# A change to a kernel

A Trainium2 kernel in raw Bass. Each change is traced through the code before it is run; then its result is given, and at the end why.

## The inputs

From the reference program:

~~~python
kernel_name = 'mk_recurrent_d1_jaxref_r8_28b398'
_drawn_inputs = setup_inputs
def setup_inputs(seed: int=0):
    np.random.seed(seed)
    _w = jnp.asarray
    def _L0_attn_setup():
        import jax, jax.numpy as jnp
        import numpy as np
        H = 16
        G = 4
        DIM = 128
        HD = DIM // H // G
        key = jax.random.key(seed)
        k1, k2, k3 = jax.random.split(key, 3)
        x = jax.random.normal(k1, (8, 512, DIM), dtype=jnp.float32)
        w_qkvw = jax.random.normal(k2, (DIM, 4 * DIM), dtype=jnp.float32) * 0.02
        w_out = jax.random.normal(k3, (DIM, DIM), dtype=jnp.float32) * 0.02
        return {'x': x, 'w_qkvw': w_qkvw, 'w_out': w_out}
    _L0_attn_in = _L0_attn_setup()
    def _L0_ffn_setup():
        import jax, jax.numpy as jnp
        import numpy as np
        B, S, D, F, E = (1, 128, 128, 512, 8)
        EPS = 1e-05
        def _sublayer(xs, g, b, W1e, b1e, W2e, b2e):
            mu = jnp.mean(xs, axis=-1, keepdims=True)
            var = jnp.mean(jnp.square(xs - mu), axis=-1, keepdims=True)
            h = (xs - mu) * jax.lax.rsqrt(var + EPS) * g + b
            return xs + jax.nn.relu(h @ W1e.T + b1e) @ W2e.T + b2e
        key = jax.random.key(seed)
        ks = jax.random.split(key, 4)
        x = jax.random.normal(ks[0], (B, S, D), jnp.float32)
        centroids = jax.random.normal(ks[1], (E, D), jnp.float32) * 0.1
        gamma = jnp.ones((E, D), jnp.float32)
        beta = jnp.zeros((E, D), jnp.float32)
        W1 = jax.random.normal(ks[2], (E, F, D), jnp.float32) * 0.02
        b1 = jnp.zeros((E, F), jnp.float32)
        W2 = jax.random.normal(ks[3], (E, D, F), jnp.float32) * 0.02
        b2 = jnp.zeros((E, D), jnp.float32)
        return {'x': x, 'centroids': centroids, 'gamma': gamma, 'beta': beta, 'W1': W1, 'b1': b1, 'W2': W2, 'b2': b2}
    _L0_ffn_in = _L0_ffn_setup()
    _d = {'L0_attn_x': _L0_attn_in['x'], 'L0_attn_w_qkvw': _L0_attn_in['w_qkvw'], 'L0_attn_w_out': _L0_attn_in['w_out'], 'L0_ffn_centroids': _L0_ffn_in['centroids'], 'L0_ffn_gamma': _L0_ffn_in['gamma'], 'L0_ffn_beta': _L0_ffn_in['beta'], 'L0_ffn_W1': _L0_ffn_in['W1'], 'L0_ffn_b1': _L0_ffn_in['b1'], 'L0_ffn_W2': _L0_ffn_in['W2'], 'L0_ffn_b2': _L0_ffn_in['b2']}
    _x0 = _d['L0_attn_x']
    _d['L0_attn_x'] = jax.random.normal(jax.random.fold_in(jax.random.key(seed), 1), (32, 256, 128), dtype=_x0.dtype)
    del _x0
    return _d
def setup_inputs(seed=0):
    import zlib
    import numpy as np
    out = dict(_drawn_inputs(seed))
    spreads = {'L0_ffn_gamma': (1.0, 0.6),
     'L0_ffn_beta': (0.0, 0.8),
     'L0_ffn_b1': (0.0, 0.8),
     'L0_ffn_b2': (0.0, 0.8)}
    factors = {'L0_attn_w_qkvw': 8.0,
     'L0_attn_w_out': 8.0,
     'L0_ffn_centroids': 8.0,
     'L0_ffn_W1': 8.0,
     'L0_ffn_W2': 8.0}
    for name, (base, spread) in spreads.items():
        noise = np.random.default_rng([zlib.crc32(name.encode()), seed]).standard_normal(out[name].shape)
        drawn = base * np.exp(spread * noise) if base else spread * noise
        out[name] = jnp.asarray(drawn.astype(out[name].dtype))
    for name, factor in factors.items():
        out[name] = (out[name] * factor).astype(out[name].dtype)
    return out
~~~

## The kernel

This version passes the check below. Parts that the changes do not touch are left out, as marked.

~~~python
from contextlib import ExitStack
import concourse.bass as bass
from concourse import mybir
F32 = mybir.dt.float32
BF16 = mybir.dt.bfloat16
I32 = mybir.dt.int32
U32 = mybir.dt.uint32
ALU = mybir.AluOpType
ACT = mybir.ActivationFunctionType
AX_X = mybir.AxisListType.X
P = 128
D = 128
B, S = 32, 256
NT = B * S // P
H = 16
NI = 4
NR = 4
C = D // NI
NP = C // 2
SCALE = 2.0 ** -0.5
EPS = 1e-5
E = 8
F = 512
FC = F // P
FT = 72
FTL = FT + 4
W1C = F + FC
GT = 8
NG = NT // GT
NBG = 4
BGT = NT // NBG
HP = NP // 2
N = HP * H
SZ = H * N
NQ = 2 * NI
FFN_BGS = (1, 2)
PER_BG = FT // len(FFN_BGS)
FFN_STEPS = [5, 4] * 4
ZERO_DMAS = -(-FTL * D // SZ)
class Count:
    def __init__(self, sem):
        self.sem, self.n, self.base = sem, 0, 0
    def inc(self, ins):
        ins.then_inc(self.sem, 1)
        self.n += 1
    def wait(self, eng):
        eng.wait_ge(self.sem, self.base + self.n)
    def step(self, eng, ins):
        self.inc(ins)
        self.wait(eng)
    def turn(self, it, per):
        self.start, self.per, self.base = self.n, per, it * per
    def left(self, turns):
        assert self.n - self.start == self.per, (self.n - self.start, self.per)
        self.n, self.base = self.start + turns * self.per, 0
def work_uses(bg, last):
    uses = []
    for q in range(NQ):
        m = q // 2
        if q % 2 == 0 and (m < NI - 1 or not last):
            uses += [(q, "vw", bg * NI + m + 1, j) for j in range(2)]
        if q == 4 and not last:
            uses += [(q, "xT", bg + 1, j) for j in range(4)]
        if q % 2 == 1 and (m < 2 or not last):
            uses += [(q, "qk", bg * NI + m + 2, j) for j in range(2)]
        if q == NQ - 1:
            uses += [(NQ, "oT", bg, j) for j in range(4)]
    return uses
def program(nc, x, w_qkvw, w_out, centroids, gamma, beta, W1, b1, W2, b2, out):
    with ExitStack() as ctx:
        def sb(name, shape, dt=F32):
            return ctx.enter_context(nc.sbuf_tensor(name, shape, dt))
        def sem(name):
            return ctx.enter_context(nc.semaphore(name))
        xs_dram = nc.dram_tensor("xs_dram", [FTL * P, D], F32, kind="Internal").ap()
        y_dram = nc.dram_tensor("y_dram", [FT * P, D], F32, kind="Internal").ap()
        xf = x.rearrange("b s d -> (b s) d")
        outf = out.rearrange("b s d -> (b s) d")
        A = sb("A", [P, SZ])
        Bb = sb("Bb", [P, SZ])
        EXY = sb("EXY", [P, 2, 3, SZ])
        QK = sb("QK", [P, 2, 2, 2, NP, H])
        VW = sb("VW", [P, 2, 2, 2, NP, H])
        x_bg = sb("x_bg", [P, BGT, D])
        xnT = sb("xnT", [P, BGT * P])
        OO = sb("OO", [P, 2 * H * D])
        OJ = sb("OJ", [P, NI, 4 * P])
        O = OO[:, 0:H * D].rearrange("p (h c) -> p h c", h=H)
        OT = OO[:, H * D:]
        xhat = sb("xhat", [P, NT * D])
        s_all = xhat
        WW = sb("WW", [P, E * W1C + E * F])
# ... lines 93 to 100 left out
        wq = sb("wq", [P, NI * NR * C])
        wo = sb("wo", [P, D])
        ident = sb("ident", [P, P])
        perm = sb("perm", [P, P])
        tri = sb("tri", [P, P], BF16)
        onesb = sb("onesb", [P, P], BF16)
        ones = sb("ones", [1, P])
        eps = sb("eps", [P, 1])
        b2row = sb("b2row", [1, E * D])
        small = OO[0:3 * E + E * FC, 3136:3136 + D]
        smallT = sb("smallT", [P, 3 * E + E * FC])
        cT, gT, bT = (smallT[:, E * n:E * n + E] for n in range(3))
        b1T = smallT[:, 3 * E:]
        RS = sb("RS", [P, NT])
        NM = sb("NM", [P, NT])
# ... lines 116 to 142 left out
        bank = [ctx.enter_context(nc.psum_tensor(f"bank{n}", [P, 512], F32)) for n in range(8)]
        work = bank[0:2]
        sums = bank[2:4]
        hT_ps, xsT_ps, y_ps, out_ps = bank[4:8]
        small_in, w_in, wraw_in = sem("small_in"), sem("w_in"), sem("wraw_in")
        x_in = [sem("x_in0"), sem("x_in1")]
        zeroed, scattered, gathered = sem("zeroed"), sem("scattered"), sem("gathered")
        consts, dve_own = sem("consts"), sem("dve_own")
# ... lines 151 to 156 left out
        route_ready, xhat_ready = sem("route_ready"), sem("xhat_ready")
        wT_ps, wT_ready, b1_ps, w1_ready = sem("wT_ps"), sem("wT_ready"), sem("b1_ps"), sem("w1_ready")
        xbg_in, xnb_ready = sem("xbg_in"), sem("xnb_ready")
        filled = {k: sem(k + "_ps") for k in ("qk", "vw", "xT", "oT")}
        ready = {k: sem(k + "_ready") for k in ("qk", "vw", "xT", "oT")}
        s_ready, exp_ready = sem("s_ready"), sem("exp_ready")
        ev0_ready, ev1_ready = sem("ev0_ready"), sem("ev1_ready")
        sum_ready, f_ready = sem("sum_ready"), sem("f_ready")
        proj_ps, proj_ready, oj_in = sem("proj_ps"), sem("proj_ready"), sem("oj_in")
        xs_in = [sem("xs_in0"), sem("xs_in1")]
        w1_in = [sem("w1_in0"), sem("w1_in1")]
# ... lines 168 to 175 left out
        def bgs(eng, body):
            body(0, None)
            with eng.Fori(0, len(FFN_BGS)) as turn:
                body(turn + FFN_BGS[0], turn)
            body(NBG - 1, None)
        def ffn_tiles(turn):
            k, steps = 0, []
            for n in FFN_STEPS:
                steps.append([(turn * PER_BG + k + j, turn * (PER_BG // 2), k + j) for j in range(n)])
                k += n
            return steps
        NF = 4 * D
# ... lines 188 to 191 left out
        def fin_rows(ap, bg, i):
            t0 = i * BGT + bg * 4
            return ap[bass.ds(t0 * P, NF // D * P), :].rearrange("(k p) d -> p k d", p=P)
        @block.sync
        def _(sp):
            def load_x(g, s):
                sp.dma_start(x_st[:, s], xf[bass.ds(g * (GT * P), GT * P), :].rearrange("(k p) d -> p k d", p=P))\
                    .then_inc(x_in[s], 16)
            load_x(0, 0)
            load_x(1, 1)
            sp.dma_start(wq[:, :], w_qkvw).then_inc(w_in, 16)
            sp.dma_start(wo[:, :], w_out).then_inc(w_in, 16)
            sp.dma_start(b2row[:, :], b2.rearrange("(a e) d -> a (e d)", a=1)).then_inc(w_in, 16)
            with sp.Fori(0, NG // 2 - 1) as it:
                for s in range(2):
                    sp.wait_ge(xn_ready, it * 2 + s + 1)
                    load_x(it * 2 + s + 2, s)
            def load_bg(bg):
                for k in range(0, BGT, GT):
                    sp.dma_start(x_bg[:, k:k + GT, :], xf[bass.ds(bg * (BGT * P) + k * P, GT * P), :]
                                 .rearrange("(k p) d -> p k d", p=P)).then_inc(xbg_in, 16)
            load_bg(0)
            def load_xs(k, half, j):
                sp.dma_start(xs[:, j % 2, :], xs_dram[bass.ds(k * P, P), :]).then_inc(xs_in[j % 2], 16)
            def load_w1(k, half, j):
                e = sp.value_load(ids[0:1, bass.ds(k, 1)], min_val=0, max_val=E - 1)
                sp.dma_start(w1slot[:, j % 2, :], W1s[:, bass.ds(e * W1C, W1C)]).then_inc(w1_in[j % 2], 16)
            for s in range(2):
                sp.sem_inc(y_out[s], 16)
                sp.sem_inc(res_out[s], 16)
            def body(bg, turn):
                if turn is None and bg == NBG - 1:
                    return
                sp.wait_ge(filled["xT"], bg * 4 + 4)
                load_bg(bg + 1)
                if turn is None:
                    sp.wait_ge(route_ready, 2)
                    sp.wait_ge(w1_ready, 1)
                    sp.wait_ge(scattered, 16 * NT)
                    for k in range(2):
                        load_xs(k, 0, k)
                        load_w1(k, 0, k)
                    for k in range(2, 4):
                        sp.wait_ge(xsT_full, k - 1)
                        load_xs(k, 0, k)
                    sp.wait_ge(h_ready, FC)
                    load_w1(2, 0, 2)
                    return
                for steps in ffn_tiles(turn):
                    for k, half, j in steps:
                        sp.wait_ge(xsT_full, k + 3)
                        load_xs(k + 4, half, j + 4)
                        sp.wait_ge(h_ready, (k + 2) * FC)
                        load_w1(k + 3, half, j + 3)
                        sp.wait_ge(y_ready, k + 2)
                        sp.dma_start(y_dram[bass.ds(k * P, P), :], ysb[:, j % 2, :]).then_inc(y_out[j % 2], 16)
            bgs(sp, body)
            def load_fin(bg, i):
                sp.dma_start(fin_x[i % 2].rearrange("p (k d) -> p k d", d=D), fin_rows(xf, bg, i))\
                    .then_inc(fx_in[i % 2], 16)
            def store_fin(bg, i):
                sp.wait_ge(res_ready, bg * NI + i + 1)
                sp.dma_start(fin_rows(outf, bg, i), fin_r[i % 2].rearrange("p (k d) -> p k d", d=D))\
                    .then_inc(res_out[i % 2], 16)
            sp.wait_ge(f_ready, NBG * NQ)
            load_fin(0, 0)
            load_fin(0, 1)
# ... lines 259 to 266 left out
            for s in range(2):
                sp.wait_ge(res_out[s], 16 * (1 + NBG * NI // 2))
        @block.gpsimd
        def _(pool):
            own = Count(pool_own)
            own.inc(pool.memset(ident[:, :], 0.0))
            own.inc(pool.memset(tri[:, :], 1.0))
            pool.memset(onesb[:, :], 1.0).then_inc(consts, 1)
            pool.memset(ones[:, :], 1.0).then_inc(consts, 1)
            pool.memset(eps[:, :], EPS).then_inc(consts, 1)
            own.wait(pool)
            pool.affine_select(out=ident[:, :], in_=ident[:, :], compare_op=ALU.not_equal, fill=1.0, base=0,
                               pattern=[[-1, P]], channel_multiplier=1).then_inc(consts, 1)
            pool.wait_ge(consts, 4)
            pool.tensor_copy(perm[:, :].rearrange("p (j m) -> p j m", j=4),
                             ident[:, :].rearrange("p (m j) -> p j m", j=4)).then_inc(consts, 1)
            pool.affine_select(out=tri[:, :], in_=tri[:, :], compare_op=ALU.is_gt, fill=0.0, base=0,
                               pattern=[[1, P]], channel_multiplier=-1).then_inc(consts, 1)
            pool.iota(tile_no[:, :], [[1, FTL]], base=0, channel_multiplier=0,
                      allow_small_or_imprecise_dtypes=True).then_inc(consts, 1)
            own.step(pool, pool.memset(zeros[:, :], 0.0))
            flat_xs = xs_dram.rearrange("(p r) d -> p (r d)", p=P)
            per, at = FTL * D, 0
            while at < per:
                n = min(SZ, per - at)
                pool.dma_start(flat_xs[:, at:at + n], zeros[:, 0:n]).then_inc(zeroed, 16)
                at += n
            pool.wait_ge(zeroed, 16 * ZERO_DMAS)
            pool.wait_ge(route_ready, 1)
            pool.wait_ge(xhat_ready, NG)
            for t in range(NT):
                pool.indirect_dma_start(out=xs_dram, out_offset=bass.IndirectOffsetOnAxis(ap=slot[:, t:t + 1], axis=0),
                                        in_=xhat[:, t * D:(t + 1) * D], in_offset=None).then_inc(scattered, 16)
            def ev1(n, q):
                if q % 2 == 0:
                    pool.wait_ge(ready["vw"], n + 2)
                pool.wait_ge(exp_ready, n + 1)
                if not (isinstance(n, int) and n < 2):
                    pool.wait_ge(sum_ready, n - 1)
                m, p0 = (q // 2) % 2, HP * (q % 2)
                pool.tensor_tensor(
                    EXY[:, q % 2, 2, :].rearrange("p (g r h) -> p g r h", g=H, h=H),
                    EXY[:, q % 2, 0, :].rearrange("p (g r h) -> p g r h", g=H, h=H),
                    VW[:, m, 1, 0, p0:p0 + HP, :].rearrange("p r g -> p g r").unsqueeze(3).broadcast_to([P, H, HP, H]),
                    ALU.mult).then_inc(ev1_ready, 1)
            ev1(0, 0)
            def body(bg, turn):
                last = turn is None and bg == NBG - 1
                for q in range(NQ):
                    if not (last and q == NQ - 1):
                        ev1(bg * NQ + q + 1, (q + 1) % NQ)
                    if last:
                        if q == 0:
                            for s in range(2):
                                pool.wait_ge(y_out[s], 16 * (1 + FT // 2))
                            pool.wait_ge(h_full, FT + 1)
                            for s in range(2):
                                pool.wait_ge(w1_in[s], 16 * ((FT + 4) // 2 - s))
                        for t in range(q * NT // NQ, (q + 1) * NT // NQ):
                            pool.indirect_dma_start(out=f_all[:, t * D:(t + 1) * D], out_offset=None, in_=y_dram,
                                                    in_offset=bass.IndirectOffsetOnAxis(ap=slot[:, t:t + 1], axis=0))\
                                .then_inc(gathered, 16)
            bgs(pool, body)
        @block.scalar
        def _(act):
# ... lines 332 to 336 left out
            act.wait_ge(smallT_ps, 1)
            act.activation(smallT[:, :], work[0][:, 0:3 * E + E * FC], ACT.Copy).then_inc(smallT_ready, 1)
            def group(g, s, first):
                act.wait_ge(var1, g * 2 + 1)
                act.activation(dev[:, :], mv[:, :, 1], ACT.Sqrt, bias=eps[:, 0:1]).then_inc(dev1, 1)
                for j in range(2):
                    act.wait_ge(xnT_ps, g * 2 + j + 1)
                    if j == 0 and not first:
                        act.wait_ge(sc_ps, g)
                    act.activation(xnT_g[:, 512 * j:512 * j + 512], work[j][:, :], ACT.Copy).then_inc(xnT_sb, 1)
                act.wait_ge(var1, g * 2 + 2)
                act.activation(dev[:, :], mv[:, :, 1], ACT.Sqrt, bias=eps[:, 0:1]).then_inc(dev1, 1)
                act.wait_ge(sc_ps, g + 1)
                act.activation(scores[:, bass.ds(g * GT, GT), :].rearrange("p t e -> p (t e)"), out_ps[:, 0:GT * E],
                               ACT.Copy).then_inc(sc_ready, 1)
            act.wait_ge(consts, 7)
            group(0, 0, True)
            group(1, 1, False)
# ... lines 355 to 359 left out
            for u in range(2 * E):
                act.wait_ge(wT_ps, u + 1)
                e = u % E
                dst = W1s[:, e * W1C:e * W1C + F] if u < E else W2s[:, e * F:(e + 1) * F]
                act.activation(dst, work[u % 2][:, :], ACT.Copy).then_inc(wT_ready, 1)
            def normalise(bg):
                act.wait_ge(xbg_in, (bg + 1) * (16 * BGT // GT))
                for k in range(BGT):
                    t = bg * BGT + k
                    ins = act.activation(x_bg[:, k, :], x_bg[:, k, :], ACT.Identity, scale=RS[:, bass.ds(t, 1)],
                                         bias=NM[:, bass.ds(t, 1)])
                ins.then_inc(xnb_ready, 1)
            def evac(kind, n, j, u):
                per = 2 if kind in ("qk", "vw") else 4
                act.wait_ge(filled[kind], n * per + j + 1)
                src = work[u % 2]
                if kind == "xT":
                    if j == 0 and not isinstance(n, int) or isinstance(n, int) and n:
                        act.wait_ge(filled["vw"], n * 2 * NI)
                    tok = xnT[:, :].rearrange("p (h b a) -> p b h a", h=H, a=H)
                    dst = tok[:, 2 * j:2 * j + 2, :, :]
                    src = src[:, :].rearrange("p (b h a) -> p b h a", b=2, h=H)
                elif kind == "oT":
                    if not isinstance(n, int) or n:
                        act.wait_ge(oj_in, n * (16 * NI * 4))
                    dst = OT.rearrange("p (m h a) -> p h m a", h=H, a=4)[:, 4 * j:4 * j + 4, :, :]
                    src = src[:, :].rearrange("p (h m a) -> p h m a", h=4, a=4)
                else:
                    parity = evac.parity
                    if not isinstance(n, int) or n >= 2:
                        act.wait_ge(s_ready if kind == "qk" else f_ready, n * 2 - 2)
                    buf = QK if kind == "qk" else VW
                    hh = H // 2
                    dst = buf[:, parity, :, :, :, hh * j:hh * j + hh].rearrange("p d r c h -> p d (r c) h")
                    src = src[:, :].rearrange("p (h rc d) -> p d rc h", h=hh, d=2)
                act.activation(dst, src, ACT.Copy).then_inc(ready[kind], 1)
            def exp(n, q):
                act.wait_ge(s_ready, n + 1)
                if not (isinstance(n, int) and n < 2):
                    act.wait_ge(sum_ready, n - 1)
                act.activation(EXY[:, q % 2, 0, :], A[:, :], ACT.Exp, scale=SCALE).then_inc(exp_ready, 1)
            def evac_xsT(k, j):
                act.wait_ge(xsT_full, k + 1)
                if not (isinstance(k, int) and k < 2):
                    act.wait_ge(h_full, k - 1)
                act.activation(xsT[:, j % 2, :], xsT_ps[:, 0:P], ACT.Copy).then_inc(xsT_ready, 1)
            def relu(k, j):
                act.wait_ge(h_full, k + 1)
                if not (isinstance(k, int) and k < 2):
                    act.wait_ge(y_full, k)
                for c in range(FC):
                    act.activation(hT[:, j % 2, c, :], hT_ps[:, c * P:(c + 1) * P], ACT.Relu,
                                   bias=w1slot[:, j % 2, F + c:F + c + 1]).then_inc(h_ready, 1)
            def evac_y(k, half, j):
                act.wait_ge(y_full, k + 2)
                act.wait_ge(y_out[j % 2], (half + j // 2 + 1) * 16)
                act.activation(ysb[:, j % 2, :], y_ps[:, 0:D], ACT.Copy).then_inc(y_ready, 1)
            act.sem_inc(y_ready, 1)
            act.sem_inc(proj_ready, 1)
            normalise(0)
            for j in range(4):
                evac("xT", 0, j, j)
            for n, (kind, c) in enumerate((("qk", 0), ("vw", 0), ("qk", 1))):
                for j in range(2):
                    evac.parity = c % 2
                    evac(kind, c, j, 2 * n + j)
            act.wait_ge(wT_ps, 2 * E)
            exp(0, 0)
            exp(1, 1)
            def evac_proj(bg):
                act.wait_ge(scattered, 16 * NT)
                for i in range(NI):
                    w = bg * NI + i
                    act.wait_ge(proj_ps, w + 1)
                    act.activation(s_all[:, bass.ds(w * 512, 512)], out_ps[:, :], ACT.Copy).then_inc(proj_ready, 1)
            def body(bg, turn):
                first, last = turn is None and bg == 0, turn is None and bg == NBG - 1
                uses = work_uses(bg, last)
                ffn = ffn_tiles(turn) if turn is not None else [[]] * NQ
                for q in range(NQ + 1):
                    for u, (qq, kind, n, j) in enumerate(uses):
                        if qq == q:
                            evac.parity = {0: 1, 1: 0, 2: 0, 3: 1, 4: 1, 5: 0, 6: 0, 7: 1}.get(q)
                            evac(kind, n, j, u)
                    if q == NQ:
                        act.wait_ge(ready["oT"], bg * 4 + 4)
                        if not isinstance(bg, int) or bg:
                            act.wait_ge(proj_ps, bg * NI)
                        for i in range(NI):
                            for j in range(4):
                                act.dma_start(OJ[C * j:C * j + C, i, :],
                                              OT[C * i:C * i + C, 4 * P * j:4 * P * (j + 1)]).then_inc(oj_in, 16)
                        if last:
                            evac_proj(bg)
                        break
                    if q == 1 and not first:
                        evac_proj(bg - 1)
                    for k, half, j in ffn[q]:
                        evac_xsT(k + 2, j + 2)
                        relu(k + 1, j + 1)
                        evac_y(k, half, j)
                    if q == 2 and not last:
                        normalise(bg + 1)
                    if not last or q < NQ - 2:
                        exp(bg * NQ + q + 2, q)
                if turn is None and not last:
                    evac_xsT(0, 0)
                    evac_xsT(1, 1)
                    relu(0, 0)
            bgs(act, body)
            with act.Fori(0, NBG) as bg:
                for i in range(NI):
# ... lines 472 to 476 left out
                    ins.then_inc(fxn_ready, 1)
                    act.wait_ge(z_ready, bg * NI + i + 1)
                    act.activation(fin_z[i % 2], fin_z[i % 2], ACT.Silu).then_inc(g_ready, 1)
        @block.tensor
        def _(pe):
            pe.wait_ge(consts, 7)
            pe.wait_ge(small_in, 64)
            rows = 3 * E + E * FC
# ... lines 485 to 508 left out
            pe.matmul(sums[0][:, :], tri[:, :], ohb[:, :], start=True, stop=True)
            pe.matmul(sums[1][:, :], onesb[:, :], ohb[:, :], start=True, stop=True).then_inc(prefix_ps, 1)
            pe.wait_ge(wraw_in, 32)
            pe.wait_ge(xnT_sb, 2 * NG)
# ... lines 513 to 526 left out
            def fill(kind, n, j, u):
                dst = work[u % 2]
                if kind == "xT":
                    if j == 0:
                        pe.wait_ge(xnb_ready, n + 1)
                    for k in range(4):
                        ins = pe.transpose(dst[:, k * P:(k + 1) * P], x_bg[:, 4 * j + k, :], ident[:, :])
                elif kind == "oT":
                    if j == 0:
                        pe.wait_ge(f_ready, n * NQ + NQ)
                    for k in range(4):
                        ins = pe.transpose(dst[:, k * P:(k + 1) * P], O[:, 4 * j + k, :], perm[:, :])
                else:
                    hh, tok = H // 2, xnT[:, :].rearrange("p (h n) -> p h n", h=H)
                    off = fill.i * NR * C + (0 if kind == "qk" else 2 * C)
                    for h in range(hh):
                        ins = pe.matmul(dst[:, h * 2 * C:(h + 1) * 2 * C], tok[:, hh * j + h, :],
                                        wq[:, off:off + 2 * C], start=True, stop=True)
                ins.then_inc(filled[kind], 1)
            def copied(kind, n, j):
                per = 2 if kind in ("qk", "vw") else 4
                pe.wait_ge(ready[kind], n * per + j + 1)
            def sum_keys(n, q):
                pe.wait_ge(ev0_ready, n + 1)
                pe.wait_ge(ev1_ready, n + 1)
                if not (isinstance(n, int) and n < 2):
                    pe.wait_ge(f_ready, n - 1)
                for g in range(H):
                    ins = pe.matmul(sums[q % 2][:, 0:3 * N], ident[:, :], EXY[:, q % 2, :, g * N:(g + 1) * N],
                                    start=(g == 0), stop=(g == H - 1))
                ins.then_inc(sum_ready, 1)
            def ffn_transpose(k, half, j):
                pe.wait_ge(xs_in[j % 2], (half + j // 2 + 1) * 16)
                if not (isinstance(k, int) and k < 1):
                    pe.wait_ge(xsT_ready, k)
                pe.transpose(xsT_ps[:, 0:P], xs[:, j % 2, :], ident[:, :]).then_inc(xsT_full, 1)
            def ffn_up(k, half, j):
                pe.wait_ge(w1_in[j % 2], (half + j // 2 + 1) * 16)
                pe.wait_ge(xsT_ready, k + 1)
                if not (isinstance(k, int) and k < 1):
                    pe.wait_ge(h_ready, k * FC)
                for c in range(FC):
                    ins = pe.matmul(hT_ps[:, c * P:(c + 1) * P], w1slot[:, j % 2, c * P:(c + 1) * P],
                                    xsT[:, j % 2, :], start=True, stop=True)
                ins.then_inc(h_full, 1)
            def ffn_down(k, half, j):
                e = pe.value_load(ids[0:1, bass.ds(k, 1)], min_val=0, max_val=E - 1)
                pe.wait_ge(y_ready, k + 1)
                pe.matmul(y_ps[:, 0:D], ones[:, :], b2row[:, bass.ds(e * D, D)], start=True, stop=False)
                pe.wait_ge(h_ready, (k + 1) * FC)
                for c in range(FC):
                    ins = pe.matmul(y_ps[:, 0:D], hT[:, j % 2, c, :], W2s[:, bass.ds(e * F + c * P, D)],
                                    start=False, stop=(c == FC - 1))
                ins.then_inc(y_full, 1)
            pe.sem_inc(y_full, 1)
            pe.wait_ge(wT_ready, 2 * E)
            pe.wait_ge(w_in, 16 * 3)
            for j in range(4):
                if j >= 2:
                    copied("xT", 0, j - 2)
                fill("xT", 0, j, j)
            copied("xT", 0, 3)
            for n, (kind, c) in enumerate((("qk", 0), ("vw", 0), ("qk", 1))):
                for j in range(2):
                    if n:
                        copied(*(("qk", 0), ("vw", 0))[n - 1], j)
                    fill.i = c % NI
                    fill(kind, c, j, 2 * n + j)
            sum_ready_first = 0
            sum_keys(sum_ready_first, 0)
            def project(bg):
                pe.wait_ge(w1_ready, 1)
                for i in range(NI):
                    w = bg * NI + i
                    pe.wait_ge(oj_in, bg * (16 * NI * 4) + 16 * NI * 4)
                    pe.wait_ge(proj_ready, w + 1)
                    for b in range(4):
                        ins = pe.matmul(out_ps[:, b * D:(b + 1) * D], OJ[:, i, b * P:(b + 1) * P], wo[:, :],
                                        start=True, stop=True)
                    ins.then_inc(proj_ps, 1)
            def body(bg, turn):
                first, last = turn is None and bg == 0, turn is None and bg == NBG - 1
                uses = work_uses(bg, last)
                if isinstance(bg, int) and bg == 0:
                    before = [("qk", 1, 0), ("qk", 1, 1)]
                else:
                    before = [("oT", bg - 1, 2), ("oT", bg - 1, 3)]
                before += [(kind, n, j) for _, kind, n, j in uses]
                ffn = ffn_tiles(turn) if turn is not None else [[]] * NQ
                for q in range(NQ + 1):
                    for u, (qq, kind, n, j) in enumerate(uses):
                        if qq == q:
                            if kind in ("qk", "vw"):
                                fill.i = (q // 2 + (1 if kind == "vw" else 2)) % NI
                                if fill.i == 0 and j == 0:
                                    pe.wait_ge(ready["xT"], bg * 4 + 8)
                            copied(*before[u])
                            fill(kind, n, j, u)
                    if q == NQ:
                        if last:
                            project(bg)
                        break
                    if q == 1 and not first:
                        project(bg - 1)
                    for k, half, j in ffn[q]:
                        ffn_transpose(k + 2, half, j + 2)
                        ffn_up(k + 1, half, j + 1)
                        ffn_down(k, half, j)
                    if not last or q < NQ - 1:
                        sum_keys(bg * NQ + q + 1, q + 1)
                if turn is None and not last:
                    ffn_transpose(0, 0, 0)
                    ffn_transpose(1, 0, 1)
                    ffn_up(0, 0, 0)
            bgs(pe, body)
        @block.vector
        def _(dve):
            own = Count(dve_own)
            def group(g, s, it, first):
                dve.wait_ge(x_in[s], (it + 1) * 16)
                for half in range(2):
# ... lines 648 to 670 left out
                    else:
# ... lines 672 to 674 left out
                        ins.then_inc(xhat_ready, 1)
            dve.wait_ge(consts, 7)
            group(0, 0, 0, True)
            group(1, 1, 0, True)
# ... lines 679 to 737 left out
            def view(t):
                return t.rearrange("p (g r h) -> p g r h", g=H, h=H)
            def keys(t):
                return t.rearrange("p r g -> p g r").unsqueeze(3).broadcast_to([P, H, HP, H])
            def queries(t):
                return t.unsqueeze(1).broadcast_to([P, H, HP, H])
            def scores_of(n, q):
                m, p0 = (q // 2) % 2, HP * (q % 2)
                if q % 2 == 0:
                    dve.wait_ge(ready["qk"], n + 2)
                if not (isinstance(n, int) and n == 0):
                    dve.wait_ge(exp_ready, n)
                for d, dst in ((0, A), (1, Bb)):
                    ins = dve.tensor_tensor(view(dst[:, :]), queries(QK[:, m, d, 0, p0:p0 + HP, :]),
                                            keys(QK[:, m, d, 1, p0:p0 + HP, :]), ALU.mult)
                own.step(dve, ins)
                own.step(dve, dve.tensor_tensor(A[:, :], A[:, :], Bb[:, :], ALU.add))
                half, src = SZ // 2, A
                while half >= N:
                    own.step(dve, dve.tensor_tensor(Bb[:, 0:half], src[:, 0:half], src[:, half:2 * half], ALU.max))
                    half, src = half // 2, Bb
                dve.tensor_tensor(A[:, :].rearrange("p (g n) -> p g n", g=H), A[:, :].rearrange("p (g n) -> p g n", g=H),
                                  Bb[:, 0:N].unsqueeze(1).broadcast_to([P, H, N]), ALU.subtract).then_inc(s_ready, 1)
            def ev0(n, q):
                m, p0 = (q // 2) % 2, HP * (q % 2)
                if q % 2 == 0:
                    dve.wait_ge(ready["vw"], n + 2)
                dve.wait_ge(exp_ready, n + 1)
                if not (isinstance(n, int) and n < 2):
                    dve.wait_ge(sum_ready, n - 1)
                dve.tensor_tensor(view(EXY[:, q % 2, 1, :]), view(EXY[:, q % 2, 0, :]),
                                  keys(VW[:, m, 0, 0, p0:p0 + HP, :]), ALU.mult).then_inc(ev0_ready, 1)
            def finish(bg, q):
                n = bg * NQ + q
                i, m, p0 = q // 2, (q // 2) % 2, HP * (q % 2)
                dve.wait_ge(sum_ready, n + 1)
                bank_ = sums[q % 2]
                own.step(dve, dve.reciprocal(rden[:, :], bank_[:, 0:N]))
                own.step(dve, dve.tensor_tensor(osb[:, :, :], bank_[:, N:3 * N].rearrange("p (d n) -> p d n", d=2),
                                                rden[:, :].unsqueeze(1).broadcast_to([P, 2, N]), ALU.mult))
                if q == 0 and not isinstance(bg, int) or q == 0 and bg:
                    dve.wait_ge(filled["oT"], bg * 4)
                dst = O[:, :, i * C + 2 * p0:i * C + 2 * p0 + 2 * HP].rearrange("p h (r d) -> p d r h", d=2)
                dve.tensor_tensor(dst, osb[:, :, :].rearrange("p d (r h) -> p d r h", h=H),
                                  VW[:, m, :, 1, p0:p0 + HP, :], ALU.mult).then_inc(f_ready, 1)
            dve.wait_ge(zeroed, 16 * ZERO_DMAS)
            scores_of(0, 0)
            scores_of(1, 1)
            ev0(0, 0)
            def body(bg, turn):
                last = turn is None and bg == NBG - 1
                for q in range(NQ):
                    if not last or q < NQ - 2:
                        scores_of(bg * NQ + q + 2, (q + 2) % NQ)
                    if not last or q < NQ - 1:
                        ev0(bg * NQ + q + 1, (q + 1) % NQ)
                    finish(bg, q)
# ... lines 795 to 801 left out
            dve.wait_ge(gathered, 16 * NT)
            dve.wait_ge(proj_ready, NBG * NI + 1)
            with dve.Fori(0, NBG) as bg:
                own.turn(bg, NI)
# ... lines 806 to 820 left out
INS = ['L0_attn_x', 'L0_attn_w_qkvw', 'L0_attn_w_out', 'L0_ffn_centroids', 'L0_ffn_gamma', 'L0_ffn_beta',
       'L0_ffn_W1', 'L0_ffn_b1', 'L0_ffn_W2', 'L0_ffn_b2']
def kernel(**inputs):
# ... lines 824 to 828 left out
    for name in INS:
        a = np.ascontiguousarray(inputs[name])
        arrays[f"in_{name}"] = a
        args.append(nc.dram_tensor(f"in_{name}", a.shape, mybir.dt.from_np(a.dtype), kind="ExternalInput").ap())
    out = nc.dram_tensor("out", inputs["L0_attn_x"].shape, F32, kind="ExternalOutput").ap()
# ... lines 834 to 837 left out
~~~

## The check

Each version is built for the chip and then run in the instruction-level simulator with its race detector on. The run must end, and the outputs must be finite and agree with the reference within bounds. A version can fail by a data race, a semaphore race, a deadlock, NaN or inf, wrong values, a read of memory that it has not written, or a refusal by the build. The simulator fills memory that was never written with NaN and refuses most reads of bytes that still belong to an earlier tile.

## Change 1, to the kernel above

~~~diff
--- before.py
+++ after.py
@@ -57,15 +57,11 @@
     uses = []
     for q in range(NQ):
         m = q // 2
-        if q % 2 == 0 and (m < NI - 1 or not last):
-            uses += [(q, "vw", bg * NI + m + 1, j) for j in range(2)]
         if q == 4 and not last:
             uses += [(q, "xT", bg + 1, j) for j in range(4)]
         if q % 2 == 1 and (m < 2 or not last):
-            uses += [(q, "qk", bg * NI + m + 2, j) for j in range(2)]
-        if q == NQ - 1:
-            uses += [(NQ, "oT", bg, j) for j in range(4)]
-    return uses
+            uses += [(q, "qkvw", bg * NI + m + 2, j) for j in range(4)]
+    return uses + [(NQ, "oT", bg, j) for j in range(4)]
 def program(nc, x, w_qkvw, w_out, centroids, gamma, beta, W1, b1, W2, b2, out):
     with ExitStack() as ctx:
         def sb(name, shape, dt=F32):
@@ -80,11 +76,11 @@
         Bb = sb("Bb", [P, SZ])
         EXY = sb("EXY", [P, 2, 3, SZ])
         QK = sb("QK", [P, 2, 2, 2, NP, H])
-        VW = sb("VW", [P, 2, 2, 2, NP, H])
+        VW = sb("VW", [P, NI, 2, 2, NP, H])
         x_bg = sb("x_bg", [P, BGT, D])
         xnT = sb("xnT", [P, BGT * P])
         OO = sb("OO", [P, 2 * H * D])
-        OJ = sb("OJ", [P, NI, 4 * P])
+        OJ = x_bg[:, :, :].rearrange("p (i k) d -> p i (k d)", i=NI)
         O = OO[:, 0:H * D].rearrange("p (h c) -> p h c", h=H)
         OT = OO[:, H * D:]
         xhat = sb("xhat", [P, NT * D])
@@ -104,9 +100,9 @@
         perm = sb("perm", [P, P])
         tri = sb("tri", [P, P], BF16)
         onesb = sb("onesb", [P, P], BF16)
-        ones = sb("ones", [1, P])
+        row0 = sb("row0", [P, P])
         eps = sb("eps", [P, 1])
-        b2row = sb("b2row", [1, E * D])
+        b2row = sb("b2row", [P, E * D])
         small = OO[0:3 * E + E * FC, 3136:3136 + D]
         smallT = sb("smallT", [P, 3 * E + E * FC])
         cT, gT, bT = (smallT[:, E * n:E * n + E] for n in range(3))
@@ -157,8 +153,9 @@
         route_ready, xhat_ready = sem("route_ready"), sem("xhat_ready")
         wT_ps, wT_ready, b1_ps, w1_ready = sem("wT_ps"), sem("wT_ready"), sem("b1_ps"), sem("w1_ready")
         xbg_in, xnb_ready = sem("xbg_in"), sem("xnb_ready")
-        filled = {k: sem(k + "_ps") for k in ("qk", "vw", "xT", "oT")}
-        ready = {k: sem(k + "_ready") for k in ("qk", "vw", "xT", "oT")}
+        filled = {k: sem(k + "_ps") for k in ("qkvw", "xT", "oT")}
+        ready = {k: sem(k + "_ready") for k in ("qkvw", "xT", "oT")}
+        vw_ready = sem("vw_ready")
         s_ready, exp_ready = sem("s_ready"), sem("exp_ready")
         ev0_ready, ev1_ready = sem("ev0_ready"), sem("ev1_ready")
         sum_ready, f_ready = sem("sum_ready"), sem("f_ready")
@@ -201,7 +198,8 @@
             load_x(1, 1)
             sp.dma_start(wq[:, :], w_qkvw).then_inc(w_in, 16)
             sp.dma_start(wo[:, :], w_out).then_inc(w_in, 16)
-            sp.dma_start(b2row[:, :], b2.rearrange("(a e) d -> a (e d)", a=1)).then_inc(w_in, 16)
+            sp.wait_ge(consts, 7)
+            sp.dma_start(b2row[0:1, :], b2.rearrange("(a e) d -> a (e d)", a=1)).then_inc(w_in, 16)
             with sp.Fori(0, NG // 2 - 1) as it:
                 for s in range(2):
                     sp.wait_ge(xn_ready, it * 2 + s + 1)
@@ -223,6 +221,8 @@
                 if turn is None and bg == NBG - 1:
                     return
                 sp.wait_ge(filled["xT"], bg * 4 + 4)
+                if turn is not None:
+                    sp.wait_ge(proj_ps, bg * NI)
                 load_bg(bg + 1)
                 if turn is None:
                     sp.wait_ge(route_ready, 2)
@@ -272,11 +272,13 @@
             own.inc(pool.memset(ident[:, :], 0.0))
             own.inc(pool.memset(tri[:, :], 1.0))
             pool.memset(onesb[:, :], 1.0).then_inc(consts, 1)
-            pool.memset(ones[:, :], 1.0).then_inc(consts, 1)
+            own.inc(pool.memset(row0[:, :], 0.0))
+            own.inc(pool.memset(b2row[:, :], 0.0))
             pool.memset(eps[:, :], EPS).then_inc(consts, 1)
             own.wait(pool)
             pool.affine_select(out=ident[:, :], in_=ident[:, :], compare_op=ALU.not_equal, fill=1.0, base=0,
                                pattern=[[-1, P]], channel_multiplier=1).then_inc(consts, 1)
+            pool.memset(row0[0:1, :], 1.0).then_inc(consts, 1)
             pool.wait_ge(consts, 4)
             pool.tensor_copy(perm[:, :].rearrange("p (j m) -> p j m", j=4),
                              ident[:, :].rearrange("p (m j) -> p j m", j=4)).then_inc(consts, 1)
@@ -299,11 +301,11 @@
                                         in_=xhat[:, t * D:(t + 1) * D], in_offset=None).then_inc(scattered, 16)
             def ev1(n, q):
                 if q % 2 == 0:
-                    pool.wait_ge(ready["vw"], n + 2)
+                    pool.wait_ge(vw_ready, n * 2 + 4)
                 pool.wait_ge(exp_ready, n + 1)
                 if not (isinstance(n, int) and n < 2):
                     pool.wait_ge(sum_ready, n - 1)
-                m, p0 = (q // 2) % 2, HP * (q % 2)
+                m, p0 = q // 2, HP * (q % 2)
                 pool.tensor_tensor(
                     EXY[:, q % 2, 2, :].rearrange("p (g r h) -> p g r h", g=H, h=H),
                     EXY[:, q % 2, 0, :].rearrange("p (g r h) -> p g r h", g=H, h=H),
@@ -370,12 +372,11 @@
                                          bias=NM[:, bass.ds(t, 1)])
                 ins.then_inc(xnb_ready, 1)
             def evac(kind, n, j, u):
-                per = 2 if kind in ("qk", "vw") else 4
-                act.wait_ge(filled[kind], n * per + j + 1)
+                act.wait_ge(filled[kind], n * 4 + j + 1)
                 src = work[u % 2]
                 if kind == "xT":
-                    if j == 0 and not isinstance(n, int) or isinstance(n, int) and n:
-                        act.wait_ge(filled["vw"], n * 2 * NI)
+                    if not isinstance(n, int) or n:
+                        act.wait_ge(filled["qkvw"], n * 4 * NI)
                     tok = xnT[:, :].rearrange("p (h b a) -> p b h a", h=H, a=H)
                     dst = tok[:, 2 * j:2 * j + 2, :, :]
                     src = src[:, :].rearrange("p (b h a) -> p b h a", b=2, h=H)
@@ -385,13 +386,17 @@
                     dst = OT.rearrange("p (m h a) -> p h m a", h=H, a=4)[:, 4 * j:4 * j + 4, :, :]
                     src = src[:, :].rearrange("p (h m a) -> p h m a", h=4, a=4)
                 else:
-                    parity = evac.parity
+                    i = evac.i
                     if not isinstance(n, int) or n >= 2:
-                        act.wait_ge(s_ready if kind == "qk" else f_ready, n * 2 - 2)
-                    buf = QK if kind == "qk" else VW
-                    hh = H // 2
-                    dst = buf[:, parity, :, :, :, hh * j:hh * j + hh].rearrange("p d r c h -> p d (r c) h")
+                        act.wait_ge(s_ready, n * 2 - 2)
+                    if not isinstance(n, int) or n >= NI:
+                        act.wait_ge(f_ready, n * 2 - 6)
+                    hh = H // 4
                     src = src[:, :].rearrange("p (h rc d) -> p d rc h", h=hh, d=2)
+                    dst = VW[:, i, :, :, :, hh * j:hh * j + hh].rearrange("p d r c h -> p d (r c) h")
+                    act.activation(dst, src[:, :, 2 * NP:, :], ACT.Copy).then_inc(vw_ready, 1)
+                    dst = QK[:, i % 2, :, :, :, hh * j:hh * j + hh].rearrange("p d r c h -> p d (r c) h")
+                    src = src[:, :, 0:2 * NP, :]
                 act.activation(dst, src, ACT.Copy).then_inc(ready[kind], 1)
             def exp(n, q):
                 act.wait_ge(s_ready, n + 1)
@@ -419,10 +424,10 @@
             normalise(0)
             for j in range(4):
                 evac("xT", 0, j, j)
-            for n, (kind, c) in enumerate((("qk", 0), ("vw", 0), ("qk", 1))):
-                for j in range(2):
-                    evac.parity = c % 2
-                    evac(kind, c, j, 2 * n + j)
+            for c in range(2):
+                for j in range(4):
+                    evac.i = c
+                    evac("qkvw", c, j, j)
             act.wait_ge(wT_ps, 2 * E)
             exp(0, 0)
             exp(1, 1)
@@ -439,7 +444,7 @@
                 for q in range(NQ + 1):
                     for u, (qq, kind, n, j) in enumerate(uses):
                         if qq == q:
-                            evac.parity = {0: 1, 1: 0, 2: 0, 3: 1, 4: 1, 5: 0, 6: 0, 7: 1}.get(q)
+                            evac.i = (q // 2 + 2) % NI
                             evac(kind, n, j, u)
                     if q == NQ:
                         act.wait_ge(ready["oT"], bg * 4 + 4)
@@ -537,15 +542,13 @@
                     for k in range(4):
                         ins = pe.transpose(dst[:, k * P:(k + 1) * P], O[:, 4 * j + k, :], perm[:, :])
                 else:
-                    hh, tok = H // 2, xnT[:, :].rearrange("p (h n) -> p h n", h=H)
-                    off = fill.i * NR * C + (0 if kind == "qk" else 2 * C)
+                    hh, tok = H // 4, xnT[:, :].rearrange("p (h n) -> p h n", h=H)
                     for h in range(hh):
-                        ins = pe.matmul(dst[:, h * 2 * C:(h + 1) * 2 * C], tok[:, hh * j + h, :],
-                                        wq[:, off:off + 2 * C], start=True, stop=True)
+                        ins = pe.matmul(dst[:, h * NR * C:(h + 1) * NR * C], tok[:, hh * j + h, :],
+                                        wq[:, fill.i * NR * C:(fill.i + 1) * NR * C], start=True, stop=True)
                 ins.then_inc(filled[kind], 1)
             def copied(kind, n, j):
-                per = 2 if kind in ("qk", "vw") else 4
-                pe.wait_ge(ready[kind], n * per + j + 1)
+                pe.wait_ge(ready[kind], n * 4 + j + 1)
             def sum_keys(n, q):
                 pe.wait_ge(ev0_ready, n + 1)
                 pe.wait_ge(ev1_ready, n + 1)
@@ -572,7 +575,7 @@
             def ffn_down(k, half, j):
                 e = pe.value_load(ids[0:1, bass.ds(k, 1)], min_val=0, max_val=E - 1)
                 pe.wait_ge(y_ready, k + 1)
-                pe.matmul(y_ps[:, 0:D], ones[:, :], b2row[:, bass.ds(e * D, D)], start=True, stop=False)
+                pe.matmul(y_ps[:, 0:D], row0[:, :], b2row[:, bass.ds(e * D, D)], start=True, stop=False)
                 pe.wait_ge(h_ready, (k + 1) * FC)
                 for c in range(FC):
                     ins = pe.matmul(y_ps[:, 0:D], hT[:, j % 2, c, :], W2s[:, bass.ds(e * F + c * P, D)],
@@ -586,12 +589,12 @@
                     copied("xT", 0, j - 2)
                 fill("xT", 0, j, j)
             copied("xT", 0, 3)
-            for n, (kind, c) in enumerate((("qk", 0), ("vw", 0), ("qk", 1))):
-                for j in range(2):
-                    if n:
-                        copied(*(("qk", 0), ("vw", 0))[n - 1], j)
-                    fill.i = c % NI
-                    fill(kind, c, j, 2 * n + j)
+            for c in range(2):
+                for j in range(4):
+                    if c or j >= 2:
+                        copied("qkvw", (4 * c + j - 2) // 4, (j - 2) % 4)
+                    fill.i = c
+                    fill("qkvw", c, j, j)
             sum_ready_first = 0
             sum_keys(sum_ready_first, 0)
             def project(bg):
@@ -608,7 +611,7 @@
                 first, last = turn is None and bg == 0, turn is None and bg == NBG - 1
                 uses = work_uses(bg, last)
                 if isinstance(bg, int) and bg == 0:
-                    before = [("qk", 1, 0), ("qk", 1, 1)]
+                    before = [("qkvw", 1, 2), ("qkvw", 1, 3)]
                 else:
                     before = [("oT", bg - 1, 2), ("oT", bg - 1, 3)]
                 before += [(kind, n, j) for _, kind, n, j in uses]
@@ -616,8 +619,8 @@
                 for q in range(NQ + 1):
                     for u, (qq, kind, n, j) in enumerate(uses):
                         if qq == q:
-                            if kind in ("qk", "vw"):
-                                fill.i = (q // 2 + (1 if kind == "vw" else 2)) % NI
+                            if kind == "qkvw":
+                                fill.i = (q // 2 + 2) % NI
                                 if fill.i == 0 and j == 0:
                                     pe.wait_ge(ready["xT"], bg * 4 + 8)
                             copied(*before[u])
@@ -744,7 +747,7 @@
             def scores_of(n, q):
                 m, p0 = (q // 2) % 2, HP * (q % 2)
                 if q % 2 == 0:
-                    dve.wait_ge(ready["qk"], n + 2)
+                    dve.wait_ge(ready["qkvw"], n * 2 + 4)
                 if not (isinstance(n, int) and n == 0):
                     dve.wait_ge(exp_ready, n)
                 for d, dst in ((0, A), (1, Bb)):
@@ -759,9 +762,9 @@
                 dve.tensor_tensor(A[:, :].rearrange("p (g n) -> p g n", g=H), A[:, :].rearrange("p (g n) -> p g n", g=H),
                                   Bb[:, 0:N].unsqueeze(1).broadcast_to([P, H, N]), ALU.subtract).then_inc(s_ready, 1)
             def ev0(n, q):
-                m, p0 = (q // 2) % 2, HP * (q % 2)
+                m, p0 = q // 2, HP * (q % 2)
                 if q % 2 == 0:
-                    dve.wait_ge(ready["vw"], n + 2)
+                    dve.wait_ge(vw_ready, n * 2 + 4)
                 dve.wait_ge(exp_ready, n + 1)
                 if not (isinstance(n, int) and n < 2):
                     dve.wait_ge(sum_ready, n - 1)
@@ -769,7 +772,7 @@
                                   keys(VW[:, m, 0, 0, p0:p0 + HP, :]), ALU.mult).then_inc(ev0_ready, 1)
             def finish(bg, q):
                 n = bg * NQ + q
-                i, m, p0 = q // 2, (q // 2) % 2, HP * (q % 2)
+                i, p0 = q // 2, HP * (q % 2)
                 dve.wait_ge(sum_ready, n + 1)
                 bank_ = sums[q % 2]
                 own.step(dve, dve.reciprocal(rden[:, :], bank_[:, 0:N]))
@@ -779,7 +782,7 @@
                     dve.wait_ge(filled["oT"], bg * 4)
                 dst = O[:, :, i * C + 2 * p0:i * C + 2 * p0 + 2 * HP].rearrange("p h (r d) -> p d r h", d=2)
                 dve.tensor_tensor(dst, osb[:, :, :].rearrange("p d (r h) -> p d r h", h=H),
-                                  VW[:, m, :, 1, p0:p0 + HP, :], ALU.mult).then_inc(f_ready, 1)
+                                  VW[:, i, :, 1, p0:p0 + HP, :], ALU.mult).then_inc(f_ready, 1)
             dve.wait_ge(zeroed, 16 * ZERO_DMAS)
             scores_of(0, 0)
             scores_of(1, 1)
~~~

### Trace

1. Hunks in order.
- `work_uses`: "vw" and "qk" entries become four "qkvw" entries at odd q; oT is appended at the end.
- `VW` gets NI chunks; `OJ` becomes a view of `x_bg`.
- `ones` becomes `row0` [P, P]; `b2row` becomes [P, E*D].
- Semaphores: `filled`/`ready` are keyed "qkvw", and `vw_ready` is added.
- SP: wait on `consts` 7, `b2row[0:1]` load, and `proj_ps` wait before `load_bg(bg + 1)` in loop turns.
- Pool: memsets of `row0`, `b2row`, `row0[0:1]`; `ev1` takes `vw_ready` and m = q // 2.
- ACT: `evac` writes VW then QK; prologue and `evac.i` change.
- PE: `fill` uses 128 columns and 4 heads; `copied`, `ffn_down`, prologue and `before` change.
- DVE: `scores_of`, `ev0` and `finish` change waits and the VW index.

2. Space. C = 32, NP = 16, H = 16. VW grows from 2048 to 4096 floats per partition (+8 KiB). OJ, NI * 512 = 2048 floats, leaves (-8 KiB). `row0` and `b2row` keep their row bytes of 512 and 4096, and a tile with fewer partitions already reserved them on all 128. Net growth is zero. `x_bg` is 16 * 128 = 2048 floats, exactly the 4 x 512 of the OJ view.

3. Evacuation shapes. One fill is 4 heads * 128 = 512 fp32, one bank. `"p (h rc d) -> p d rc h"` with hh = 4, d = 2 gives rc = 64. Q and K are rc 0..31, V and W rc 32..63. Each destination is d = 2, (r c) = 32, h = 4. The r step is NP*H and the c step is H, so the merge is regular. ACT reading fp32 PSUM and writing SBUF is legal.

4. Constants. The increments are `onesb`, `eps`, `ident`, `row0[0:1]`, making 4 for `pool.wait_ge(consts, 4)`; then perm, tri, iota reach 7. `own.wait(pool)` covers the zeroing of `row0` and `b2row` before later increments, and SP waits for 7 before loading row 0. Could SP stall Pool here? Pool needs nothing from SP up to the iota, so no. The bias matmul sums 128 rows, of which only row 0 is nonzero: the same value as before.

5. Chunk counts. Chunk c completes at 4c+4. With n = 2c, `n * 2 + 4` matches for both `ready["qkvw"]` and `vw_ready`. QK reuse at chunk n follows chunk n-2, whose last score is 2n-3, so s_ready 2n-2 fits. VW reuse follows chunk n-4, whose last finish is 2n-7, so f_ready 2n-6 fits.
At q = 1, chunk 4bg+2 waits for s_ready 8bg+2, which DVE meets in earlier trips. At q = 7, chunk 4bg+5 waits for 8bg+8; `scores_of` index 8bg+7 was issued at q = 5. These do not cycle.

6. Work banks. Prologue qkvw j = 2 waits for j = 0 of that chunk; c = 1, j = 0 gives index 2, chunk 0, j 2, the same bank. A body before the last has 4 fills at each odd q plus 4 xT plus 4 oT, an even number, so `work[u % 2]` alternation carries over. `before` starts with (1, 2), (1, 3), matching the last two prologue fills. The xT overwrite waits for filled qkvw (bg+1)*16, and chunk 4bg+3 is filled at q = 3, before xT at q = 4.

7. The aliased buffer, memory order. Body 0: `load_bg(1)`, normalise, xT(1) transposed at q = 4, then at q = NQ ACT issues the OJ DMAs into those bytes after evacuating xT(1), whose `filled` wait covers the transposes. `project(0)` reads OJ in body 1. SP in body 1 waits `proj_ps` >= 1 * 4 before `load_bg(2)`, so the load cannot overwrite OJ under the reads. In the last body nothing is loaded, and ACT waits for proj_ps 12 before rewriting. The data order holds.

8. Is that SP wait reachable without a cycle? SP executes in order, and in a loop turn its lines are: wait filled xT, `sp.wait_ge(proj_ps, bg * NI)`, `load_bg(bg + 1)`, then the FFN loads for all steps. For turn 0, bg = 1, it stops for proj_ps 4.
Who raises it? Among printed lines only `project`, and for bg = 1 `project(0)` stands under `if q == 1 and not first`. PE's q = 0 trip comes first and ends with `for k, half, j in ffn[q]`. FFN_STEPS[0] is 5, so k = 0..4 must run before `project(0)`.

9. What do those five steps need? SP's body 0 loads xs tiles 0, 1, 2, 3 and w1 tiles 0, 1, 2. Thus `xs_in[0]` is 32, `xs_in[1]` is 32, `w1_in[0]` is 32 and `w1_in[1]` is 16.
- k = 0: `ffn_transpose(2, 0, 2)` waits xs_in[0] >= 32, met; `ffn_up(1)` waits w1_in[1] >= 16, met.
- k = 1: `ffn_transpose(3)` waits xs_in[1] >= 32, met; `ffn_up(2)` waits w1_in[0] >= 32, met.
- k = 2: `ffn_transpose(4, 0, 4)` waits xs_in[0] >= (0 + 2 + 1) * 16 = 48. The third load of that parity is `load_xs(k + 4, ...)` with k = 0 in SP's turn 0, behind the proj_ps wait.
PE therefore stops at 48, before `project(0)`, and SP stops at proj_ps 4. Each waits on the other.

10. Can hidden code open it? An early `proj_ps` increment in the left-out PE lines would break `act.wait_ge(proj_ps, w + 1)` in `evac_proj`, which for w = 0 must mean that project group 0 is done. The earlier version had no such SP wait, so SP was free to feed the steps. ACT cannot help either: at q = 0 its FFN steps wait for `xsT_full` 5, which PE never raises. The cycle does not depend on timing.

11. Weighing. Nothing printed fails before body 1: space, shapes, constants, chunk counts and the aliased bytes close. The new wait protects OJ, yet it stands before SP's FFN loads while PE needs those loads before it can project. Left-out lines (93 to 100 among them) might hold another alias, but none is visible. The forecast is a certain deadlock in the first loop turn.

Verdict before the run: it deadlocks (chance of passing: 3 in 100).

### Result

The version deadlocked.

~~~text
DeadlockException: Deadlock detected!
simulate(): machine quiescent with 7 timeline(s) still parked — deadlock:
  Core 0: PE waits for SP, SP waits for PE.
  The program has branches, so an instruction said to be still to come may never run.
  Core 0: PE is stuck at I-4469 (RegisterAlu, just before kernel.py:565): xs_in0 (Sem148) is 32 and must be >= 48. SP I-198 (DMACopy, kernel.py:213) would add 16, but comes 6 instructions after I-8999, where SP is stuck; 17 more instructions would add to it.
  Core 0: SP is stuck at I-8999 (FusedRegOps, just before kernel.py:209): proj_ps (Sem145) is 0 and must be >= 4. PE I-4736 (Matmult, kernel.py:607) would add 1, but comes 110 instructions after I-4469, where PE is stuck; 11 more instructions would add to it.
  Core 0: DVE is stuck at I-8210 (TensorTensor, kernel.py:754): exp_ready (Sem140) is 10 and must be >= 11. ACT I-2493 (Activation, kernel.py:405) would add 1, but comes 31 instructions after I-2436, where ACT is stuck; 13 more instructions would add to it.
  Core 0: ACT is stuck at I-2436 (EventSemaphore, just before kernel.py:410): xsT_full (Sem154) is 4 and must be >= 5. PE I-4331 (Matmult, kernel.py:565) adds 1 on each pass of its loop, and PE is stuck in that loop at I-4469; 35 more instructions would add to it.
  Core 0: PL is stuck at I-1773 (RegisterAlu, just before kernel.py:309): exp_ready (Sem140) is 10 and must be >= 11. ACT I-2493 (Activation, kernel.py:405) would add 1, but comes 31 instructions after I-2436, where ACT is stuck; 13 more instructions would add to it.
~~~

## Trying a fix

Steps 8 and 9 found this: SP at `proj_ps` 0 of 4, PE at `xs_in0` 32 of 48. A repair must keep the wait before `load_bg(bg + 1)` but place both after SP's first five FFN steps, which PE and ACT finish before `project(bg - 1)`.

~~~diff
--- before.py
+++ after.py
@@ -222,8 +222,6 @@
                     return
                 sp.wait_ge(filled["xT"], bg * 4 + 4)
-                if turn is not None:
-                    sp.wait_ge(proj_ps, bg * NI)
-                load_bg(bg + 1)
                 if turn is None:
+                    load_bg(bg + 1)
                     sp.wait_ge(route_ready, 2)
                     sp.wait_ge(w1_ready, 1)
@@ -238,5 +236,8 @@
                     load_w1(2, 0, 2)
                     return
-                for steps in ffn_tiles(turn):
+                for q, steps in enumerate(ffn_tiles(turn)):
+                    if q == 1:
+                        sp.wait_ge(proj_ps, bg * NI)
+                        load_bg(bg + 1)
                     for k, half, j in steps:
                         sp.wait_ge(xsT_full, k + 3)
~~~

For k = 4, SP's waits in turn 0 are `xsT_full` 7, `h_ready` 24 and `y_ready` 6, all met by q = 0 work. PE can then project, and the load lands before `normalise(bg + 1)` at q = 2, which precedes no step that SP needs sooner. Sizes and increment totals stay. The remaining risk is a hidden alias of `x_bg`, likely among the left-out final views, that would meet the last `OJ` contents; this weighs modestly against a pass. Chance of passing: 86 in 100.

The patched version passed the check.

The run confirms that PE gets past the five steps of `ffn[0]` and that the aliased bytes stay ordered in the simulator; the patched version was not run on a chip. The patch cures the fault, and the wait on `proj_ps` still guards every loop load of `x_bg`. The try's "must" is too strict: by the printed waits, SP's steps k = 0 to 2 already load xs tile 6 and w1 tile 5 and store y tile 2, which is all that PE and ACT need from SP's loop steps to get through their first five and finish `project(bg - 1)`. The place after five steps is sufficient, not the only one. It gives up issuing that load ahead of the first five FFN steps' loads. The forecast's hidden alias was likely only by its own words, and none showed.

## Why change 1 failed

The rule comes from the code: each engine runs its stream in order, so a wait must not stand ahead of the work that its own increment depends on. Before the change `OJ` had its own tensor, and SP's load waited only for `filled["xT"]`, which PE had raised in the body before. The Trainium skill's page on debugging hangs lists unsatisfiable semaphore waits as a cause, so a chip would hang too.

The trace in hindsight. The forecast was right. Steps 8 and 9 decided it; the message does not name the step, k = 2, but `xsT_full` at 4 fits it, since that step transposes tile 4, and step 10 matches ACT's stop. Recounted, one detail is false: step 8 says that PE's q = 0 trip ends with the `ffn[q]` loop, but `sum_keys` follows it. That changes nothing, since the five steps still come before `project(0)`. The patched version keeps the chunk counts, work banks, `row0` matmul and `OJ` alias of steps 2 to 7, so the simulator accepts those together. The doubt about left-out PE lines in step 10 is settled: `proj_ps` was 0. Step 11's doubt about another alias in left-out lines brought no fault in the patched version either.

To carry over. When a wait is added to an engine's in-order stream, as for an aliased buffer here, list every later load, store and increment in that stream and check whether the engine that must meet the wait needs one of them first, directly or through another engine. Count by tile, with the look-ahead loads already issued.
